# A change to a kernel

A Trainium2 kernel in raw Bass. Each change is traced through the code before it is run; then its result is given, and at the end why.

## The inputs

From the reference program:

~~~python
kernel_name = 'mk_decoder_postln_d4_seqx_r8_060aa7'
~~~

The reference program's inputs, by name, type and shape:

~~~text
x: float32 [32, 128, 128]
ctx_1024: float32 [32, 77, 128]
mask_SxS2_fk1: float32 [128, 77]
mask_BxSxS2_ik0: int32 [32, 128, 77]
L0_attn_Wq: float32 [128, 128]
L0_attn_Wk: float32 [128, 128]
L0_attn_Wv: float32 [128, 128]
L0_attn_Wo: float32 [128, 128]
L0_xattn_Wq1: float32 [8, 128, 16]
L0_xattn_Wk1: float32 [8, 128, 16]
L0_xattn_Wv1: float32 [8, 128, 16]
L0_xattn_Wo1: float32 [128, 128]
L0_xattn_Wq2: float32 [8, 128, 16]
L0_xattn_Wk2: float32 [8, 128, 16]
L0_xattn_Wv2: float32 [8, 128, 16]
L0_xattn_Wo2: float32 [128, 128]
L0_xattn_E1: float32 [64, 128]
L0_xattn_D1: float32 [128, 64]
L0_xattn_E2: float32 [64, 128]
L0_xattn_D2: float32 [128, 64]
L0_xattn_g1: float32 [128]
L0_xattn_b1: float32 [128]
L0_xattn_g2: float32 [128]
L0_xattn_b2: float32 [128]
L0_xattn_g3: float32 [128]
L0_xattn_b3: float32 [128]
L0_ffn_Wr: float32 [128, 32]
L0_ffn_br: float32 [32]
L0_ffn_Wg_s: float32 [128, 64]
L0_ffn_bg_s: float32 [64]
L0_ffn_Wu_s: float32 [128, 64]
L0_ffn_bu_s: float32 [64]
L0_ffn_Wd_s: float32 [64, 128]
L0_ffn_bd_s: float32 [128]
L0_ffn_Wg: float32 [32, 128, 64]
L0_ffn_bg: float32 [32, 64]
L0_ffn_Wu: float32 [32, 128, 64]
L0_ffn_bu: float32 [32, 64]
L0_ffn_Wd: float32 [32, 64, 128]
L0_ffn_bd: float32 [32, 128]
L1_attn_w_q: float32 [16, 128, 64]
L1_attn_w_k: float32 [16, 128, 64]
L1_attn_w_v: float32 [16, 128, 64]
L1_attn_w_o: float32 [1024, 128]
L1_xattn_Wq: float32 [128, 128]
L1_xattn_bq: float32 [128]
L1_xattn_Wk: float32 [128, 128]
L1_xattn_bk: float32 [128]
L1_xattn_Wv: float32 [128, 128]
L1_xattn_bv: float32 [128]
L1_xattn_Wo: float32 [128, 128]
L1_xattn_bo: float32 [128]
L1_ffn_w1_w: float32 [512, 128]
L1_ffn_w1_s: float32 [512]
L1_ffn_w2_w: float32 [512, 128]
L1_ffn_w2_s: float32 [512]
L1_ffn_h1_w: float32 [512, 512]
L1_ffn_h1_s: float32 [512]
L1_ffn_h2_w: float32 [512, 512]
L1_ffn_h2_s: float32 [512]
L1_ffn_w3_w: float32 [128, 512]
L1_ffn_w3_s: float32 [128]
L2_attn_Wq: float32 [128, 128]
L2_attn_bq: float32 [128]
L2_attn_Wk: float32 [128, 128]
L2_attn_bk: float32 [128]
L2_attn_Wv: float32 [128, 128]
L2_attn_bv: float32 [128]
L2_attn_Wp: float32 [128, 128]
L2_attn_bp: float32 [128]
L2_xattn_Wq: float32 [128, 128]
L2_xattn_bq: float32 [128]
L2_xattn_Wk: float32 [128, 128]
L2_xattn_bk: float32 [128]
L2_xattn_Wv: float32 [128, 128]
L2_xattn_bv: float32 [128]
L2_xattn_Wo: float32 [128, 128]
L2_xattn_bo: float32 [128]
L2_ffn_gate_W: float32 [8, 128]
L2_ffn_w1_e: float32 [8, 128, 512]
L2_ffn_w3_e: float32 [8, 128, 512]
L2_ffn_w2_e: float32 [8, 512, 128]
L2_ffn_w1_s: float32 [8, 128, 64]
L2_ffn_w3_s: float32 [8, 128, 64]
L2_ffn_w2_s: float32 [8, 64, 128]
L3_attn_Wq: float32 [128, 128]
L3_attn_bq: float32 [128]
L3_attn_Wk: float32 [128, 128]
L3_attn_bk: float32 [128]
L3_attn_Wv: float32 [128, 128]
L3_attn_bv: float32 [128]
L3_attn_Wo: float32 [128, 128]
L3_attn_bo: float32 [128]
L3_attn_rel_emb: float32 [511, 8]
L3_xattn_Wq: float32 [128, 128]
L3_xattn_Wk: float32 [128, 128]
L3_xattn_Wv: float32 [128, 128]
L3_xattn_Wo: float32 [128, 128]
L3_ffn_integration_weight: float32 [128]
L3_ffn_mu: float32 [128]
L3_ffn_router_w1: float32 [128, 32]
L3_ffn_router_b1: float32 [32]
L3_ffn_router_w2: float32 [32, 8]
L3_ffn_router_b2: float32 [8]
L3_ffn_halt_w1: float32 [128, 32]
L3_ffn_halt_b1: float32 [32]
L3_ffn_halt_w2: float32 [32, 1]
L3_ffn_halt_b2: float32 [1]
L3_ffn_expert_w1: float32 [8, 256, 64]
L3_ffn_expert_b1: float32 [8, 64]
L3_ffn_expert_w2: float32 [8, 64, 384]
L3_ffn_expert_b2: float32 [8, 384]
L3_ffn_shared_w1: float32 [256, 64]
L3_ffn_shared_b1: float32 [64]
L3_ffn_shared_w2: float32 [64, 384]
L3_ffn_shared_b2: float32 [384]
L3_ffn_shared_weight: float32 []
L3_ffn_refine_w1: float32 [128, 256]
L3_ffn_refine_b1: float32 [256]
L3_ffn_refine_w2: float32 [256, 128]
L3_ffn_refine_b2: float32 [128]
~~~

## The kernel

This version passes the check below. Parts that the changes do not touch are left out, as marked.

~~~python
from contextlib import ExitStack
import numpy as np
import concourse.bass as bass
from concourse import mybir
F32 = mybir.dt.float32
BF16 = mybir.dt.bfloat16
I32 = mybir.dt.int32
U32 = mybir.dt.uint32
ALU = mybir.AluOpType
ACT = mybir.ActivationFunctionType
AX = mybir.AxisListType
ENG = mybir.EngineType
P = 128
NB = 4
# ... lines 15 to 21 left out
L0A, L0X, L0F, L1A, L1X, L1F, L2A, L2X, L2F, L3A, L3X, L3F = range(12)
LN_KEYS = [L0A, "x1", "x2", "x3", L0X, L0F, L1A, L1X, L1F, L2A, L2X, L2F, L3A, L3X, L3F]
# ... lines 24 to 26 left out
TURNS = ([(k, g) for k in ("in", L0A, "x1") for g in range(NG)] + [("x2", 0), (L0X, 0), ("x2", 1), (L0X, 1)]
# ... lines 28 to 30 left out
        self.sem = sem
# ... lines 32 to 34 left out
def build(nc, dram, cols, out, steps):
    ctx = ExitStack()
    with ctx:
        def sb(name, shape, dt=F32):
            return ctx.enter_context(nc.sbuf_tensor(name, shape, dt))
        ps = ctx.enter_context(nc.psum_tensor("ps", [P, 8, T], F32))
# ... lines 41 to 50 left out
        xT = [sb(f"xT{g}", [P, T]) for g in G]
# ... lines 52 to 68 left out
        def W(L, name, rows=P):
            o, r, c = cols[L][name]
            t = w_first[L] if L in (L0A, L0X) else (w_even if L % 2 == 0 else w_odd)
            return t[0:r, o:o + c]
# ... lines 73 to 86 left out
        w_loaded = {L: signal(f"weights_loaded_{L}", []) for L in range(2, 12)}
# ... lines 88 to 94 left out
        res_ready = signal("residual_ready", [("x1", 0), ("x3", 0), ("x1", 1), ("x3", 1), ("x2", 0), ("x2", 1)]
                           + pairs([L1X, L2A, L2X, L3A]))
        sub_ready = signal("sublayer_result", SUBS)
        xT_psum = signal("transposed_state", TURNS)
        xT_ready = signal("xT_ready", TURNS)
        layer_done = signal("sublayer_products_done", list(range(12)))
        def bank(k):
            return ps[:, k, :]
        def bcast(a, n):
            return a.rearrange("p (m o) -> p m o", o=1).to_broadcast([a.shape[0], a.shape[1], n])
        def each_sequence(row):
            return row.rearrange("p (o d) -> p o d", o=1).to_broadcast([P, NB, P])
        def pe_turn_state(pe, key, g):
            if key == "in":
                pe.wait_ge(x_loaded.sem, 16 * NG)
            else:
                pe.wait_ge(x_ready.sem, x_ready[key, g])
            for b in range(NB):
                mm = nc.tensor.transpose(ps[:, 6 + g, b * P:(b + 1) * P], src_of(key)[g][:, b, :], ident)
            mm.then_inc(xT_psum.sem, 1)
        def src_of(key):
            return y_tok if key in ("x1", "x2") else x_tok
        def act_copy_state(act, key, g, out, **kw):
            act.wait_ge(xT_psum.sem, xT_psum[key, g])
            nc.scalar.activation(out, bank(6 + g), ACT.Identity, **kw).then_inc(xT_ready.sem, 1)
# ... lines 120 to 127 left out
        def dve_normalise(dve, key, g, out):
            dve.wait_ge(rstd_ready.sem, rstd_ready[key, g])
            for b in range(NB):
                i = nc.vector.tensor_scalar(out[:, b, :], y_tok[g][:, b, :], mean_var[g][:, b, 0:1],
                                            rstd[g][:, b:b + 1], ALU.subtract, ALU.mult)
            i.then_inc(x_ready.sem, 1)
        def dve_sum(dve, key, g, residual=None, twice=False):
            dve.wait_ge(sub_ready.sem, sub_ready[key, g])
            res = x_tok[g] if residual is None else residual
            if key in ("x2", "x3", L1X, L2A, L2X, L3A):
# ... lines 138 to 183 left out
        def pe_l0a(pe):
# ... lines 185 to 199 left out
            def project_heads(g):
# ... lines 201 to 204 left out
                if g:
                    pe_turn_state(pe, L0A, 0)
# ... lines 207 to 211 left out
            for g in G:
                pe_turn_state(pe, "in", g)
            pe.wait_ge(xT_ready.sem, xT_ready["in", 1])
# ... lines 215 to 230 left out
        def act_l0a(act):
            def elu_parts(j):
# ... lines 233 to 235 left out
                nc.scalar.activation(a_ex[j % 2], ps[:, 7, 0:2 * P], ACT.Relu, scale=-1.0)
# ... lines 237 to 239 left out
                nc.scalar.activation(a_ex[j % 2], a_ex[j % 2], ACT.Exp, scale=-1.0).then_inc(a_elu.sem, 1)
            for g in G:
                act_copy_state(act, "in", g, xT[g][:, :])
# ... lines 243 to 249 left out
            act_copy_state(act, L0A, 0, xT[0][:, :])
        def dve_l0a(dve):
# ... lines 252 to 256 left out
            def heads(j):
# ... lines 258 to 267 left out
                nc.vector.tensor_reduce(a_den[u], a_kq[u].rearrange("p (h d) -> p h d", d=8), AX.X, ALU.add)
                nc.vector.tensor_reduce(a_num[u], a_pr[u].rearrange("p (n d) -> p n d", d=8), AX.X, ALU.add)
# ... lines 270 to 272 left out
                nc.vector.reciprocal(a_den[u], a_den[u])
                nc.vector.drain()
                nc.vector.tensor_tensor(a_o[g][:, b, :].rearrange("p (h e) -> p h e", e=8),
                                        a_num[u].rearrange("p (h e) -> p h e", e=8), bcast(a_den[u], 8), ALU.mult)\
# ... lines 277 to 330 left out
        def pe_l0x(pe):
# ... lines 332 to 334 left out
            def project(n, j):
                g, b = divmod(j, NB)
                if b == 0:
                    if n == 0 and g:
                        pe_turn_state(pe, L0A, g)
                    key = L0A if n == 0 else "x1"
                    if n == 1:
                        pe_turn_state(pe, "x1", g)
                    pe.wait_ge(xT_ready.sem, xT_ready[key, g])
# ... lines 344 to 382 left out
            def hidden(g):
                pe.wait_ge(xT_ready.sem, xT_ready["x2", g])
# ... lines 385 to 394 left out
            for i in range(len(X2) + 2):
# ... lines 396 to 403 left out
                if i == 14:
                    pe_turn_state(pe, "x2", 0)
# ... lines 406 to 410 left out
            pe_turn_state(pe, "x2", 1)
# ... lines 412 to 414 left out
        def act_l0x(act):
            act.wait_ge(x_fold.sem, 1)
            nc.scalar.activation(x_M[0], ps[:, 4, 0:P], ACT.Copy)
            nc.scalar.activation(x_M[1], ps[:, 4, P:2 * P], ACT.Copy, scale=0.5).then_inc(x_M_ready.sem, 1)
            def ffn_state(g):
                act_copy_state(act, "x2", g, x_yT[g], scale=W(L0X, "g2c"), bias=W(L0X, "b2c"))
            def ffn_gate(g):
                act.wait_ge(x_hp.sem, x_hp[g])
                nc.scalar.activation(x_th[g], bank(4 + g), ACT.Tanh, scale=0.5).then_inc(x_tn.sem, 1)
            def copy_state(n, g):
                if n == 0:
                    act_copy_state(act, L0A, g, xT[g][:, :])
                else:
                    act_copy_state(act, "x1", g, x_yT[g], scale=W(L0X, "g1c"), bias=W(L0X, "b1c"))
            for i, (n, j) in enumerate(X2):
# ... lines 430 to 432 left out
                nc.scalar.activation(x_D[j % 2], x_D[j % 2], ACT.Exp, scale=0.5).then_inc(x_exp.sem, 1)
# ... lines 434 to 446 left out
        def dve_l0x(dve):
            def shift(n, j):
# ... lines 449 to 454 left out
                if n == 0:
# ... lines 456 to 458 left out
                    nc.vector.tensor_reduce(m[:, 0:8], d[:, 0:8, :], AX.X, ALU.max)
                    nc.vector.tensor_reduce(m[:, 8:16], s[:, 8:16, :], AX.X, ALU.max)
                    nc.vector.drain()
                    nc.vector.tensor_tensor(d[:, 0:8, :], d[:, 0:8, :], bcast(m[:, 0:8], 16), ALU.subtract)
                    i = nc.vector.tensor_tensor(d[:, 8:16, :], s[:, 8:16, :], bcast(m[:, 8:16], 16), ALU.subtract)
                else:
                    nc.vector.tensor_reduce(m, s, AX.X, ALU.max)
                    nc.vector.drain()
                    i = nc.vector.tensor_tensor(d, s, bcast(m, 16), ALU.subtract)
                i.then_inc(x_shift.sem, 1)
            def soft(n, j):
# ... lines 470 to 472 left out
                nc.vector.tensor_reduce(m, d, AX.X, ALU.add)
                nc.vector.drain()
                nc.vector.reciprocal(m, m)
                nc.vector.drain()
                nc.vector.tensor_tensor(d, d, bcast(m, 16), ALU.mult).then_inc(x_sm.sem, 1)
# ... lines 478 to 551 left out
        def split3(src, dst):
            nc.vector.tensor_copy(dst[:, :, 0, :], src)
            nc.vector.drain()
            nc.vector.tensor_tensor(src, src, dst[:, :, 0, :], ALU.subtract)
            nc.vector.drain()
            nc.vector.tensor_copy(dst[:, :, 1, :], src)
            nc.vector.drain()
            nc.vector.tensor_tensor(src, src, dst[:, :, 1, :], ALU.subtract)
            nc.vector.drain()
            return nc.vector.tensor_copy(dst[:, :, 2, :], src)
# ... lines 562 to 594 left out
        def pe_l0f_route(pe, g):
            if g == 0:
                pe.wait_ge(w_loaded[L0F].sem, 16)
            pe_turn_state(pe, L0X, g)
            pe.wait_ge(xT_ready.sem, xT_ready[L0X, g])
# ... lines 600 to 657 left out
        def act_affinity(act, g):
            act.wait_ge(f_bias.sem, f_bias[g])
            nc.scalar.activation(f_rep[g], f_lg[g], ACT.Tanh, scale=0.5).then_inc(f_tanh.sem, 1)
        def act_l0f_affinity(act):
            act_copy_state(act, L0X, 0, xT[0][:, :])
            act_affinity(act, 0)
        def act_l0f(act):
            def weights(g):
                act.wait_ge(f_turn.sem, f_turn[g])
                nc.scalar.activation(f_wT3[g], bank(4 + g)[0:96, 0:T // 2].bitcast(BF16), ACT.Copy)\
                    .then_inc(f_wc.sem, 1)
            for i, (g, p) in enumerate(FP):
                rows = P if p < 16 else 64
                if p == 0:
                    weights(g)
                if i == 5:
                    act_copy_state(act, L0X, 1, xT[1][:, :])
# ... lines 675 to 693 left out
        def dve_l0f_weights(dve, g):
# ... lines 695 to 702 left out
            nc.vector.tensor_reduce(f_sum[g], f_top[g], AX.X, ALU.add)
# ... lines 704 to 707 left out
            nc.vector.reciprocal(f_sum[g], f_sum[g])
            nc.vector.tensor_tensor(f_lg[g], f_lg[g], f_rep[g], ALU.mult)
            nc.vector.drain()
            nc.vector.tensor_tensor(f_lg[g], f_lg[g], bcast(f_sum[g], 32), ALU.mult)
            nc.vector.drain()
            split3(f_lg[g], f_w3[g]).then_inc(f_split.sem, 1)
        def dve_l0f(dve):
            dve.wait_ge(w_loaded[L0F].sem, 16)
            nc.vector.tensor_copy(f_bdf, W(L0F, "bd", 96))
            nc.vector.drain()
            split3(f_bdf.rearrange("p (o d) -> p o d", o=1), f_bd3.rearrange("p (o s) d -> p o s d", o=1))\
# ... lines 719 to 776 left out
        def pe_l1a(pe):
            pe.wait_ge(w_loaded[L1A].sem, 16)
# ... lines 779 to 841 left out
            pe_turn_state(pe, L0F, 0)
            pe.wait_ge(xT_ready.sem, xT_ready[L0F, 0])
            values(0)
            project(0)
            for i in range(NU + 4):
# ... lines 847 to 852 left out
                if i == 5:
                    pe_turn_state(pe, L0F, 1)
                    pe.wait_ge(xT_ready.sem, xT_ready[L0F, 1])
# ... lines 856 to 863 left out
                if i == NU + 1:
                    pe.wait_ge(b_sub.sem, b_sub[NU - 1])
                    pe_context_part(pe, L1X, "k")
                if i == NU + 2:
                    pe_context_queries(pe, L1X, 0)
                if i == NU + 3:
                    pe_context_part(pe, L1X, "v")
# ... lines 871 to 873 left out
        def act_l1a(act):
# ... lines 875 to 888 left out
            act_copy_state(act, L0F, 0, xT[0][:, :])
            values(0)
            project(0)
            for i in range(NU + 5):
# ... lines 893 to 897 left out
                if i < NU:
                    act.wait_ge(b_sub.sem, b_sub[i])
                    nc.scalar.activation(b_P[i % 3], b_P[i % 3], ACT.Exp, scale=0.125).then_inc(b_exp.sem, 1)
                if i == 5:
                    act_copy_state(act, L0F, 1, xT[1][:, :])
# ... lines 903 to 912 left out
                if i == NU + 2:
                    act_context_part(act, L1X, "k")
                    act_copy_state(act, L1A, 0, xT[0][:, :])
            result(1)
            act_context_part(act, L1X, "v")
        def dve_l1a(dve):
            def less_max(i):
                dve.wait_ge(b_sc.sem, b_sc[i])
                if i >= 3:
                    dve.wait_ge(b_pt.sem, b_pt[i - 3])
                s = ps[:, 0:2, :].rearrange("p o (m k) -> p (o m) k", k=P)
                nc.vector.tensor_reduce(b_max[i % 2], s, AX.X, ALU.max)
                nc.vector.drain()
                nc.vector.tensor_tensor(b_P[i % 3], s, bcast(b_max[i % 2], P), ALU.subtract).then_inc(b_sub.sem, 1)
            def sums(i):
                dve.wait_ge(b_exp.sem, b_exp[i])
                nc.vector.tensor_reduce(b_sum[i % 3], b_P[i % 3], AX.X, ALU.add)
                nc.vector.drain()
                nc.vector.reciprocal(b_sum[i % 3], b_sum[i % 3]).then_inc(b_rs.sem, 1)
# ... lines 932 to 936 left out
            for i in range(NU + 5):
                if i < NU:
                    less_max(i)
# ... lines 940 to 949 left out
                if i == 14:
                    dve_context_columns(dve, L1X)
                    dve_sum(dve, L1A, 0, twice=True)
            dve_context_queries(dve, L1X, 0)
            dve_norm(dve, L1A, 1, twice=True)
        def pool_l1a(pool):
            pool_context_zero(pool, L1X)
            for i in range(NU):
                pool.wait_ge(b_rs.sem, b_rs[i])
                nc.gpsimd.tensor_tensor(b_P[i % 3], b_P[i % 3], bcast(b_sum[i % 3], P), ALU.mult).then_inc(b_nm.sem, 1)
# ... lines 960 to 962 left out
        SMALL = [L1X, L2X, L3A, L3X]
# ... lines 964 to 966 left out
        cl = [(L, w, g) for L in (L1X, L2X, L3X) for w in "kv" for g in G]
# ... lines 968 to 975 left out
        c_sub = signal("c_less_max", us)
# ... lines 977 to 1019 left out
        PREV = {L1X: L1A, L2X: L2A, L3A: L2F, L3X: L3A}
# ... lines 1021 to 1031 left out
                mm = nc.tensor.transpose(ps[0:nk, 4 + h // 4, (h % 4) * P:(h % 4 + 1) * P], m["P"][u % 3][:, h, :],
                                         ident)
# ... lines 1034 to 1057 left out
        def act_exp(act, L, u, scale):
            act.wait_ge(c_sub.sem, c_sub[L, u])
            p = CB[L]["P"][u % 3]
            nc.scalar.activation(p, p, ACT.Exp, scale=scale).then_inc(c_exp.sem, 1)
# ... lines 1062 to 1072 left out
        def dve_less_max(dve, L, u):
# ... lines 1074 to 1081 left out
            if L in (L2X, L3X):
                j = u // 2
                neg = m["neg"][:, j if L == L3X else 0, :].rearrange("p (r k) -> p r k", r=1).to_broadcast([P, 4, KC])
                scale = float(np.float32(8.0) ** np.float32(0.5 if L == L3X else -0.5))
                for o in range(2):
                    nc.vector.scalar_tensor_tensor(out=p4[:, o, :, :], in0=s[:, o, :, :], scalar=scale, in1=neg,
                                                   op0=ALU.mult, op1=ALU.add)
                nc.vector.drain()
                nc.vector.tensor_reduce(mx, p, AX.X, ALU.max)
                nc.vector.drain()
                i = nc.vector.tensor_tensor(p, p, bcast(mx, m["nk"]), ALU.subtract)
            else:
                nc.vector.tensor_reduce(mx.rearrange("p (o r) -> p o r", o=2), s, AX.X, ALU.max)
                nc.vector.drain()
                i = nc.vector.tensor_tensor(p4, s, mx.rearrange("p (o r q) -> p o r q", o=2, q=1)
                                            .to_broadcast([P, 2, 4, m["nk"]]), ALU.subtract)
            i.then_inc(c_sub.sem, 1)
        def dve_sums(dve, L, u):
            m = CB[L]
            dve.wait_ge(c_exp.sem, c_exp[L, u])
            nc.vector.tensor_reduce(m["sum"][u % 3], m["P"][u % 3], AX.X, ALU.add)
            nc.vector.drain()
            nc.vector.reciprocal(m["sum"][u % 3], m["sum"][u % 3]).then_inc(c_rs.sem, 1)
# ... lines 1105 to 1111 left out
        def pool_probs(pool, L, u):
            m = CB[L]
            pool.wait_ge(c_rs.sem, c_rs[L, u])
            nc.gpsimd.tensor_tensor(m["P"][u % 3], m["P"][u % 3], bcast(m["sum"][u % 3], m["nk"]), ALU.mult)\
                .then_inc(c_nm.sem, 1)
        def pe_context_part(pe, L, w):
            for g in G:
                if w == "k":
                    if g == 0:
                        pe.wait_ge(w_loaded[L].sem, 16)
# ... lines 1122 to 1130 left out
        def act_context_part(act, L, w):
# ... lines 1132 to 1134 left out
            for g in G:
                act.wait_ge(c_kvp.sem, c_kvp[L, w, g])
                if w == "k":
                    for r in range(4):
                        kw = {} if L == L3X else {"bias": m["bk"][:, r:r + 1]}
                        i = nc.scalar.activation(m["k"][g][:, :, r, :],
                                                 ps[:, g, 0:NB * KC].rearrange("p (b k) -> p b k", b=NB),
                                                 ACT.Identity, scale=C("res4")[:, r:r + 1], **kw)
# ... lines 1143 to 1146 left out
        def dve_context_columns(dve, L):
            m = CB[L]
            dve.wait_ge(w_loaded[L].sem, 16)
            if L != L3X:
                nc.vector.tensor_scalar(m["bk"], C("res4"), W(L, "bk"), None, ALU.mult)
            if L == L2X:
# ... lines 1153 to 1164 left out
        def pe_context_queries(pe, L, g):
            pe_turn_state(pe, PREV[L], g)
            pe.wait_ge(xT_ready.sem, xT_ready[PREV[L], g])
# ... lines 1168 to 1175 left out
        def pe_context(L):
            m = CB[L]
            def run(pe):
                def scores(u):
                    j, half = divmod(u, 2)
                    g, b = divmod(j, NB)
                    if u == 0:
                        pe.wait_ge(c_vc.sem, c_vc[L, 1])
                    if u % 8 == 0:
                        pe.wait_ge(c_qc.sem, c_qc[L, g])
                    if u >= 2:
                        pe.wait_ge(c_sub.sem, c_sub[L, u - 2])
                    for i in range(2):
                        r = 32 * (2 * half + i)
                        mm = nc.tensor.matmul(ps[:, 2 * (u % 2) + i, 0:4 * KC], m["q"][g][r:r + 32, b * P:(b + 1) * P],
                                              m["k"][g][r:r + 32, b, :, :], start=True, stop=True,
                                              tile_position=(r, 0))
                    mm.then_inc(c_sc.sem, 1)
                if L == L2X:
                    pe_context_queries(pe, L, 0)
                for i in range(16 + 3):
                    if i == 5:
                        pe_context_queries(pe, L, 1)
                    if i < 16:
                        scores(i)
                    if 0 <= i - 3:
                        pe_heads(pe, L, i - 3)
                    if 0 <= i - 2 < 16:
# ... lines 1204 to 1209 stand in the diff
        def act_context(L):
            m = CB[L]
            scale = float(1.0 / np.sqrt(np.float32(8.0))) if L == L1X else 1.0
            def run(act):
                if L == L2X:
                    act_copy_state(act, L2A, 0, xT[0][:, :])
                for i in range(16 + 2):
                    if i == 5:
                        act_copy_state(act, PREV[L], 1, xT[1][:, :])
                    if i < 16:
                        act_exp(act, L, i, scale)
                    if 0 <= i - 2:
# ... lines 1222 to 1228 stand in the diff
            def run(dve):
                if L == L2X:
                    dve_context_queries(dve, L, 0)
                for i in range(16 + 2):
                    if i == 6:
                        dve_context_queries(dve, L, 1)
                    if i < 16:
                        dve_less_max(dve, L, i)
                    if i == 14:
                        dve_normalise(dve, L, 0, x_tok[0])
                    if 0 <= i - 1 < 16:
                        dve_sums(dve, L, i - 1)
                    if 0 <= i - 2:
# ... lines 1242 to 1247 stand in the diff
            m = CB[L]
            def run(pool):
                if L != L3X:
                    pool_add_bias(pool, L, PREV[L], 0, W(L, "bo"))
                for u in U:
                    if u == 7 and L != L3X:
                        pool_add_bias(pool, L, PREV[L], 1, W(L, "bo"))
                    pool_probs(pool, L, u)
                    if u == 12:
                        pool_rstd(pool, L, 0)
                pool_rstd(pool, L, 1)
            return run
        c = Carve(1)
        g_h = [c.take(4 * T).rearrange("p (c t) -> p c t", c=4) for g in G]
        g_y = [c.take(4 * T).rearrange("p (c t) -> p c t", c=4) for g in G]
        g_th = [c.take(T) for _ in range(2)]
        g_t = c.take(T)
        g_sT = [c.take(T) for g in G]
        g_s1h = c.take(4)
        g_s12 = c.take(4)
        GC = [(g, c) for g in G for c in range(4)]
        g_const = signal("g_scales", [0])
        g_gu = signal("g_gate_up", GC)
        g_tanh = signal("g_tanh", GC)
        g_in = signal("g_gated", GC)
        g_mm = signal("g_hidden_products", [(s, g, c) for s in range(2) for (g, c) in GC])
# ... lines 1274 to 1291 stand in the diff
                    if c == 0 and s == 0:
                        pe.wait_ge(g_in.sem, g_in[g, 3])
                    elif c == 0:
                        pe.wait_ge(g_gelu.sem, g_gelu[s - 1, g, 3])
                    if n >= 2:
                        pe.wait_ge(g_gelu.sem, n - 1)
                    for k in range(4):
                        mm = nc.tensor.matmul(bank(4 + n % 2), W(L1F, w)[:, k * T + c * P:k * T + (c + 1) * P],
                                              src[g][:, k, :], start=(k == 0), stop=(k == 3))
                    mm.then_inc(g_mm.sem, 1)
            for g in G:
                pe.wait_ge(g_gelu.sem, g_gelu[1, g, 3])
                for k in range(4):
                    mm = nc.tensor.matmul(bank(6 + g), W(L1F, "w3")[:, k * P:(k + 1) * P], g_h[g][:, k, :],
                                          start=(k == 0), stop=(k == 3))
                mm.then_inc(g_acc.sem, 1)
# ... lines 1308 to 1322 stand in the diff
                    nc.scalar.activation(dst[g][:, c, :], bank(4 + c % 2), ACT.Gelu, scale=W(L1F, w + "s")[:, c:c + 1])\
                        .then_inc(g_gelu.sem, 1)
# ... lines 1325 to 1336 stand in the diff
                                               op0=ALU.add, op1=ALU.mult)
                nc.vector.drain()
                nc.vector.scalar_tensor_tensor(out=g_h[g][:, c, :], in0=g_t, scalar=g_s12[:, c:c + 1],
                                               in1=bank(2 + i % 2), op0=ALU.mult, op1=ALU.mult).then_inc(g_in.sem, 1)
                nc.vector.drain()
            for g in G:
                dve_norm(dve, L1F, g)
        def pool_l1f(pool):
            for g in G:
                pool_rstd(pool, L1F, g)
        c = Carve(0)
        d_q = [c.take(T) for g in G]
        d_kv = [c.take(NB * 2 * P).rearrange("p (b w d) -> p b w d", b=NB, w=2) for g in G]
        d_e = [c.take(T) for g in G]
        d_f = [c.take(T) for g in G]
        d_KV = [c.take(T) for g in G]
        d_oT = [c.take(T) for g in G]
        d_pr = signal("d_projected", [(w, g) for g in G for w in ("q", "kv")])
        d_min = signal("d_min", [(w, g) for g in G for w in "qk"])
        d_exp = signal("d_exp", [(w, g) for g in G for w in "qk"])
        d_feat = signal("d_features", list(G))
        d_kvp = signal("d_kv_products", list(G))
        d_blk = signal("d_kv_blocks", list(G))
        d_op = signal("d_heads", list(G))
        d_oc = signal("d_heads_copied", list(G))
        def pe_l2a(pe):
            pe.wait_ge(w_loaded[L2A].sem, 16)
            for g in G:
                pe_turn_state(pe, L1F, g)
                pe.wait_ge(xT_ready.sem, xT_ready[L1F, g])
# ... lines 1367 to 1384 left out
            pe_context_part(pe, L2X, "k")
# ... lines 1386 to 1391 left out
            pe_context_part(pe, L2X, "v")
            nc.tensor.drain().then_inc(layer_done.sem, 1)
        def act_l2a(act):
            for g in G:
                act_copy_state(act, L1F, g, xT[g][:, :])
            for g in G:
                for w, buf in (("q", d_e[g]), ("k", d_f[g])):
                    act.wait_ge(d_min.sem, d_min[w, g])
                    nc.scalar.activation(buf, buf, ACT.Exp).then_inc(d_exp.sem, 1)
# ... lines 1401 to 1403 left out
            for w in "kv":
                act_context_part(act, L2X, w)
        def dve_l2a(dve):
            dve.wait_ge(w_loaded[L2A].sem, 16)
# ... lines 1408 to 1431 left out
            dve_context_columns(dve, L2X)
            for g in G:
                dve_norm(dve, L2A, g)
        def pool_l2a(pool):
            pool_context_zero(pool, L2X)
            for g in G:
                pool_add_bias(pool, L2A, L1F, g, W(L2A, "bo"))
# ... lines 1439 to 1441 left out
        e_lg = [c.take(NB * 8).rearrange("p (b e) -> p b e", b=NB) for g in G]
        e_top = [c.take(NB * 8).rearrange("p (b e) -> p b e", b=NB) for g in G]
        e_idx = [c.take(NB * 8).bitcast(U32).rearrange("p (b e) -> p b e", b=NB) for g in G]
        e_idf = [c.take(NB * 8).rearrange("p (b e) -> p b e", b=NB) for g in G]
        e_sel = [c.take(NB * 16).rearrange("p (s b e) -> p s b e", s=2, b=NB) for g in G]
        e_m = [c.take(NB) for g in G]
        e_w3 = [c.take(NB * 12).bitcast(BF16).rearrange("p (b s e) -> p b s e", b=NB, s=3) for g in G]
# ... lines 1449 to 1454 left out
        EX = [(g, e) for g in G for e in range(8)]
        e_route = signal("e_logits", list(G))
        e_sub = signal("e_logits_less_max", list(G))
        e_exp = signal("e_exp", list(G))
        e_split = signal("e_weights_split", list(G))
        e_turn = signal("e_weights_turned", list(G))
        e_wc = signal("e_weights_copied", list(G))
        e_sp = signal("e_weights_spread", EX)
        e_xs = signal("e_state_weighted", EX)
        e_gu = signal("e_gate_up", EC)
        e_silu = signal("e_silu", EC)
        e_hid = signal("e_hidden", EC)
        e_down = signal("e_down", EC)
        e_copied = signal("e_result_copied", list(G))
        def top_two(lg, top, idx, idf, sel):
            for b in range(NB):
                nc.vector.max(top[:, b, :], lg[:, b, :])
            nc.vector.drain()
            for b in range(NB):
                nc.vector.max_index(idx[:, b, :], top[:, b, :], lg[:, b, :])
            nc.vector.drain()
            nc.vector.tensor_copy(idf, idx)
            nc.vector.drain()
            iota = C("iota8").rearrange("p (o e) -> p o e", o=1).to_broadcast([P, NB, 8])
            for k in range(2):
                i = nc.vector.tensor_tensor(sel[:, k, :, :], idf[:, :, k:k + 1].to_broadcast([P, NB, 8]), iota,
# ... lines 1481 to 1497 stand in the diff
                    mm = nc.tensor.transpose(bank(5)[0:24, 0:T // 2].bitcast(BF16)[:, b * P:(b + 1) * P],
                                             e_w3[g][:, b, :, :].rearrange("p s e -> p (s e)"), ident_bf[:, :])
                mm.then_inc(e_turn.sem, 1)
            def spread(g, e):
                if e == 0:
                    pe.wait_ge(e_wc.sem, e_wc[g])
                if (g, e) > (0, 0):
                    pe.wait_ge(e_xs.sem, e_xs[g, e] - 1)
                nc.tensor.matmul(bank(4), expand8[:, e * P:(e + 1) * P], e_wT3[g], start=True, stop=True)\
                    .then_inc(e_sp.sem, 1)
            def gate_up(i):
                g, n = EC[i]
                if i >= 2:
                    pe.wait_ge(e_hid.sem, i - 1)
                if n < 32:
                    w1, w3 = W(L2F, "w1")[:, n * P:(n + 1) * P], W(L2F, "w3")[:, n * P:(n + 1) * P]
                    x3 = e_xw[(n // 4) % 2]
                    if n % 4 == 0:
                        pe.wait_ge(e_xs.sem, e_xs[g, n // 4])
                else:
                    m = n - 32
                    w1, w3 = W(L2F, "w1s")[:, m * P:(m + 1) * P], W(L2F, "w3s")[:, m * P:(m + 1) * P]
                    x3 = xT[g][:, :]
                nc.tensor.matmul(bank(i % 2), w1, xT[g][:, :], start=True, stop=True)
                nc.tensor.matmul(bank(2 + i % 2), w3, x3, start=True, stop=True).then_inc(e_gu.sem, 1)
            def down(i):
                g, n = EC[i]
# ... lines 1525 to 1531 stand in the diff
                gate_up(i)
                if i >= 1:
                    down(i - 1)
# ... lines 1535 to 1541 stand in the diff
                    spread(1, 0)
                if i == 39:
                    pe_turn_result(pe, L2F, 0, e_copied, e_sT)
# ... lines 1545 to 1568 stand in the diff
                if i >= 2:
                    act.wait_ge(e_hid.sem, i - 1)
                nc.scalar.activation(e_sg[i % 2], bank(i % 2), ACT.Silu).then_inc(e_silu.sem, 1)
# ... lines 1572 to 1599 stand in the diff
                    k = EX.index((g, e)) - 2
# ... lines 1601 to 1614 stand in the diff
                if n < 32:
                    j = nc.vector.tensor_tensor(e_h[i % 2], bank(2 + i % 2), e_sg[i % 2], ALU.mult)
                else:
                    j = nc.vector.scalar_tensor_tensor(out=e_h[i % 2], in0=bank(2 + i % 2), scalar=0.0625,
                                                       in1=e_sg[i % 2], op0=ALU.mult, op1=ALU.mult)
                j.then_inc(e_hid.sem, 1)
                if n < 32 and n % 4 == 1 and n // 4 + 1 < 8:
                    weighted(g, n // 4 + 1)
                if i == 34:
                    weighted(1, 0)
                if i == 40:
                    dve_sum(dve, L2F, 0)
                if i == 41:
                    dve_normalise(dve, L2F, 0, x_tok[0])
            dve_norm(dve, L2F, 1)
        def pool_l2f(pool):
            for g in G:
                pool_rstd(pool, L2F, g)
        R = CB[L3A]
        RB = 32
        r_q = signal("r_queries_spread", range(8))
        r_mm = signal("r_position_terms", range(RB))
        r_ea = signal("r_terms_low", range(RB // 2))
        r_ed = signal("r_terms_high", range(RB // 2))
        r_k = signal("r_keys", list(G))
        r_v = signal("r_values", list(G))
        def pe_l3a(pe):
            pe.wait_ge(w_loaded[L3A].sem, 16)
            for g in G:
                pe_turn_state(pe, L2F, g)
                pe.wait_ge(xT_ready.sem, xT_ready[L2F, g])
# ... lines 1646 to 1665 left out
            def scores(u):
# ... lines 1667 to 1672 left out
                if u >= 2:
                    pe.wait_ge(c_sub.sem, c_sub[L3A, u - 2])
# ... lines 1675 to 1683 left out
            for i in range(16 + 3):
# ... lines 1685 to 1692 left out
                if i == 16:
                    pe.wait_ge(c_sub.sem, c_sub[L3A, 15])
# ... lines 1695 to 1704 left out
        def act_l3a(act):
            for g in G:
                act_copy_state(act, L2F, g, xT[g][:, :])
            act.wait_ge(c_mask.sem, c_mask[L3A])
            for g in G:
                act.wait_ge(r_k.sem, r_k[g])
                for r in range(4):
                    i = nc.scalar.activation(R["k"][g][:, :, r, :], bank(4 + g).rearrange("p (b k) -> p b k", b=NB),
                                             ACT.Identity, scale=R["rs"][:, r:r + 1], bias=R["bk"][:, r:r + 1])
# ... lines 1714 to 1724 left out
            for i in range(16 + 2):
# ... lines 1726 to 1731 left out
                if i == 17:
                    act_context_part(act, L3X, "k")
                    act_copy_state(act, L3A, 0, xT[0][:, :])
            act_heads(act, L3A, 1)
            act_context_part(act, L3X, "v")
        def dve_l3a(dve):
            dve.wait_ge(w_loaded[L3A].sem, 16)
# ... lines 1739 to 1778 left out
        def pool_l3a(pool):
            pool.wait_ge(layer_done.sem, layer_done[L2F])
            for g in G:
                nc.gpsimd.memset(R["v"][g], 0.0).then_inc(c_zero.sem, 1)
            for g in G:
                pool_add_bias(pool, L3A, L2F, g, W(L3A, "bo"))
# ... lines 1785 to 1852 left out
        def pe_l3f(pe):
            pe.wait_ge(w_loaded[L3F].sem, 16)
# ... lines 1855 to 1937 left out
            for g in G:
                if g == 1:
                    pe.wait_ge(i_taken.sem, i_taken["router", 0])
                pe_turn_state(pe, L3X, g)
                pe.wait_ge(xT_ready.sem, xT_ready[L3X, g])
# ... lines 1943 to 1976 left out
        def act_l3f(act):
# ... lines 1978 to 1986 left out
            def halt(s):
                take(("halt", s), i_th[ST[s][0]], f=ACT.Tanh, scale=0.5, bias=i_hb)
            def gates(s, j):
# ... lines 1990 to 1997 left out
                nc.scalar.activation(i_sp[q % 2], i_sp[q % 2], ACT.Exp, scale=-1.0)
# ... lines 1999 to 2001 left out
                nc.scalar.activation(i_tg[q % 2], bank(o + 2), ACT.Tanh, scale=0.5).then_inc(i_act.sem, 1)
                if it:
                    act.wait_ge(i_ctl.sem, i_ctl[q, 0])
                    nc.scalar.activation(i_ta[q % 2], bank(o), ACT.Tanh, scale=0.5).then_inc(i_act.sem, 1)
            def refine(g):
                for k in range(2):
                    take(("refine", g, k), i_h[g][k], f=ACT.Gelu, bias=W(L3F, "fb1")[:, k:k + 1])
                take(("refine", g, 2), i_res[g], f=ACT.Identity, scale=W(L3F, "iw"), bias=i_iwb)
            act.wait_ge(w_loaded[L3F].sem, 16)
            nc.scalar.activation(i_mix[:, 0:1], W(L3F, "sw"), ACT.Tanh, scale=0.5)
            for g in G:
                act_copy_state(act, L3X, g, xT[g][:, :])
                take(("router", g), i_rh[g], 32, f=ACT.Gelu, bias=W(L3F, "rb1", 32))
            for g in G:
                act.wait_ge(i_less.sem, i_less[g])
                nc.scalar.activation(i_lg[g], i_lg[g], ACT.Exp).then_inc(i_exp.sem, 1)
# ... lines 2018 to 2045 left out
        def dve_l3f(dve):
            dve.wait_ge(w_loaded[L3F].sem, 16)
# ... lines 2048 to 2051 left out
            def split_biases():
                nc.vector.tensor_copy(i_b2f, W(L3F, "eb2", 24))
                nc.vector.drain()
                split3(i_b2f.rearrange("p (o d) -> p o d", o=1), i_b2.rearrange("p (o s) d -> p o s d", o=1))
# ... lines 2056 to 2064 left out
            def less_max(g):
                dve.wait_ge(i_logit.sem, i_logit[g])
                rb2 = W(L3F, "rb2").rearrange("p (o e) -> p o e", o=1).to_broadcast([P, NB, 8])
                nc.vector.tensor_tensor(i_lg[g], ps[:, 3 * g, 0:32].rearrange("p (b e) -> p b e", b=NB), rb2, ALU.add)
                nc.vector.drain()
                nc.vector.tensor_reduce(i_m[g], i_lg[g], AX.X, ALU.max)
                nc.vector.drain()
                nc.vector.tensor_tensor(i_lg[g], i_lg[g], bcast(i_m[g], 8), ALU.subtract).then_inc(i_less.sem, 1)
            def select(g):
                dve.wait_ge(i_exp.sem, i_exp[g])
                nc.vector.tensor_reduce(i_m[g], i_lg[g], AX.X, ALU.add)
# ... lines 2076 to 2078 left out
                nc.vector.reciprocal(i_m[g], i_m[g])
# ... lines 2080 to 2082 left out
                nc.vector.tensor_tensor(i_lg[g], i_lg[g], bcast(i_m[g], 8), ALU.mult)
                nc.vector.drain()
                top_two(i_lg[g], i_top[g], i_idx[g], i_idf[g], i_one[g])
# ... lines 2086 to 2088 left out
                nc.vector.tensor_reduce(i_m[g], i_top[g][:, :, 0:2], AX.X, ALU.add)
                nc.vector.drain()
                nc.vector.reciprocal(i_m[g], i_m[g])
# ... lines 2092 to 2094 left out
                nc.vector.tensor_tensor(i_top[g], i_top[g], bcast(i_m[g], 8), ALU.mult)
                nc.vector.drain()
                split3(i_top[g], i_s3[g][2]).then_inc(i_sel.sem, 1)
            def to_mean(g):
                nc.vector.tensor_scalar(i_d[g], xT[g][:, :], W(L3F, "mu"), -2.0, ALU.subtract, ALU.mult)
# ... lines 2100 to 2143 left out
            for g in G:
                less_max(g)
# ... lines 2146 to 2193 left out
        for L, fs in ((L0X, (pe_l0x, act_l0x, dve_l0x, pool_l0x)), (L0F, (pe_l0f, act_l0f, dve_l0f, pool_l0f)),
                      (L1A, (pe_l1a, act_l1a, dve_l1a, pool_l1a)),
                      (L1X, (pe_context(L1X), act_context(L1X), dve_context(L1X), pool_context(L1X))),
                      (L1F, (pe_l1f, act_l1f, dve_l1f, pool_l1f)), (L2A, (pe_l2a, act_l2a, dve_l2a, pool_l2a)),
                      (L2X, (pe_context(L2X), act_context(L2X), dve_context(L2X), pool_context(L2X))),
                      (L2F, (pe_l2f, act_l2f, dve_l2f, pool_l2f)), (L3A, (pe_l3a, act_l3a, dve_l3a, pool_l3a)),
# ... lines 2200 to 2221 left out
        with nc.Fori(0, steps) as step:
            with nc.Block() as block:
                @block.sync
                def _(sp):
# ... lines 2226 to 2235 left out
                    for L in range(2, last):
# ... lines 2237 to 2241 left out
                        sp.dma_start(t[:, 0:cols[L]["_width"]], dram[f"w{L}"]).then_inc(w_loaded[L].sem, 16)
                    for g in G:
                        k = [L0A, L0X, L0F, L1A, L1X, L1F, L2A, L2X, L2F, L3A, L3X, L3F][last - 1]
# ... lines 2245 to 2266 left out
def arrange(inp):
# ... lines 2268 to 2322 left out
    def scale(n):
        return f[n].reshape(-1, P).T
    packs[5] = [("w1", chunks("L1_ffn_w1_w")), ("w2", chunks("L1_ffn_w2_w")), ("h1", chunks("L1_ffn_h1_w")),
                ("h2", chunks("L1_ffn_h2_w")), ("w3", chunks("L1_ffn_w3_w")),
                *[(f"{n}s", scale(f"L1_ffn_{n}_s")) for n in ("w1", "w2", "h1", "h2", "w3")]]
# ... lines 2328 to 2337 left out
    packs[8] = [("gate", T_("L2_ffn_gate_W")), ("w1", experts("L2_ffn_w1_e")), ("w3", experts("L2_ffn_w3_e")),
                ("w2", down("L2_ffn_w2_e")), ("w1s", experts("L2_ffn_w1_s")), ("w3s", experts("L2_ffn_w3_s")),
# ... lines 2340 to 2392 left out
~~~

## The check

Each version is built for the chip and then run in the instruction-level simulator with its race detector on. The run must end, and the outputs must be finite and agree with the reference within bounds. A version can fail by a data race, a semaphore race, a deadlock, NaN or inf, wrong values, a read of memory that it has not written, or a refusal by the build. The simulator fills memory that was never written with NaN and refuses most reads of bytes that still belong to an earlier tile.

## Change 1, to the kernel above

~~~diff
--- before.py
+++ after.py
@@ -1204,6 +1204,14 @@
                         pe_probs_turn(pe, L, i - 2)
                     if i == 12:
                         pe_project_heads(pe, L, 0)
+                    if i == 16 and L == L2X:
+                        pe_l2f_route(pe, 0)
+                    if i == 16 and L == L1X:
+                        pe_turn_state(pe, L1X, 0)
+                    if i == 17 and L == L1X:
+                        pe_l1f_gate_up(pe, 0)
+                if L == L1X:
+                    pe_l1f_gate_up(pe, 1)
                 pe_project_heads(pe, L, 1)
                 nc.tensor.drain().then_inc(layer_done.sem, 1)
             return run
@@ -1222,7 +1230,16 @@
                         act_turned(act, L, i - 2)
                     if i == 11:
                         act_heads(act, L, 0)
+                    if i == 17 and L == L1X:
+                        act_copy_state(act, L1X, 0, xT[0][:, :])
+                    if i == 17 and L == L2X:
+                        act_copy_state(act, L2X, 0, xT[0][:, :])
                 act_heads(act, L, 1)
+                if L == L1X:
+                    for n in range(2):
+                        act_l1f_tanh(act, n)
+                if L == L2X:
+                    act_l2f_exps(act, 0)
             return run
         def dve_context(L):
             m = CB[L]
@@ -1242,6 +1259,11 @@
                         dve_turned(dve, L, i - 2)
                     if i == 13:
                         dve_sum(dve, L, 0)
+                    if i == 15 and L == L1X:
+                        dve_l1f_scales(dve)
+                if L == L2X:
+                    dve_l2f_less_max(dve, 0)
+                    dve_l2f_weights(dve, 0)
                 dve_norm(dve, L, 1)
             return run
         def pool_context(L):
@@ -1274,18 +1296,25 @@
         g_gelu = signal("g_gelu", [(s, g, c) for s in range(2) for (g, c) in GC])
         g_acc = signal("g_result", list(G))
         g_copied = signal("g_result_copied", list(G))
+        def pe_l1f_gate_up(pe, i):
+            g, c = GC[i]
+            if i == 0:
+                pe.wait_ge(w_loaded[L1F].sem, 16)
+                pe.wait_ge(c_sub.sem, c_sub[L1X, 15])
+            if c == 0:
+                pe.wait_ge(xT_ready.sem, xT_ready[L1X, g])
+            if i >= 2:
+                pe.wait_ge(g_in.sem, i - 1)
+            for k, w in ((0, "w1"), (2, "w2")):
+                mm = nc.tensor.matmul(bank(k + i % 2), W(L1F, w)[:, c * P:(c + 1) * P], xT[g][:, :],
+                                      start=True, stop=True)
+            mm.then_inc(g_gu.sem, 1)
         def pe_l1f(pe):
-            pe.wait_ge(w_loaded[L1F].sem, 16)
             for i, (g, c) in enumerate(GC):
-                if c == 0:
-                    pe_turn_state(pe, L1X, g)
-                    pe.wait_ge(xT_ready.sem, xT_ready[L1X, g])
                 if i >= 2:
-                    pe.wait_ge(g_in.sem, i - 1)
-                for k, w in ((0, "w1"), (2, "w2")):
-                    mm = nc.tensor.matmul(bank(k + i % 2), W(L1F, w)[:, c * P:(c + 1) * P], xT[g][:, :],
-                                          start=True, stop=True)
-                mm.then_inc(g_gu.sem, 1)
+                    if c == 0:
+                        pe_turn_state(pe, L1X, g)
+                    pe_l1f_gate_up(pe, i)
             for s, (w, src) in enumerate((("h1", g_h), ("h2", g_y))):
                 for i, (g, c) in enumerate(GC):
                     n = 8 * s + i
@@ -1308,15 +1337,20 @@
             for g in G:
                 pe_turn_result(pe, L1F, g, g_copied, g_sT)
             nc.tensor.drain().then_inc(layer_done.sem, 1)
+        def act_l1f_tanh(act, i):
+            g, c = GC[i]
+            if i == 0:
+                act.wait_ge(g_const.sem, 1)
+            act.wait_ge(g_gu.sem, g_gu[g, c])
+            if i >= 2:
+                act.wait_ge(g_in.sem, i - 1)
+            nc.scalar.activation(g_th[i % 2], bank(i % 2), ACT.Tanh, scale=g_s1h[:, c:c + 1]).then_inc(g_tanh.sem, 1)
         def act_l1f(act):
-            act.wait_ge(g_const.sem, 1)
             for i, (g, c) in enumerate(GC):
-                if c == 0:
-                    act_copy_state(act, L1X, g, xT[g][:, :])
-                act.wait_ge(g_gu.sem, g_gu[g, c])
                 if i >= 2:
-                    act.wait_ge(g_in.sem, i - 1)
-                nc.scalar.activation(g_th[i % 2], bank(i % 2), ACT.Tanh, scale=g_s1h[:, c:c + 1]).then_inc(g_tanh.sem, 1)
+                    if c == 0:
+                        act_copy_state(act, L1X, g, xT[g][:, :])
+                    act_l1f_tanh(act, i)
             for s, (w, dst) in enumerate((("h1", g_y), ("h2", g_h))):
                 for g, c in GC:
                     act.wait_ge(g_mm.sem, g_mm[s, g, c])
@@ -1325,12 +1359,13 @@
             for g in G:
                 act.wait_ge(g_acc.sem, g_acc[g])
                 nc.scalar.activation(g_sT[g], bank(6 + g), ACT.Identity, scale=W(L1F, "w3s")).then_inc(g_copied.sem, 1)
-        def dve_l1f(dve):
+        def dve_l1f_scales(dve):
             dve.wait_ge(w_loaded[L1F].sem, 16)
             nc.vector.tensor_scalar(g_s1h, W(L1F, "w1s"), 0.5, None, ALU.mult)
             nc.vector.drain()
             nc.vector.tensor_tensor(g_s12, g_s1h, W(L1F, "w2s"), ALU.mult)
             nc.vector.drain().then_inc(g_const.sem, 1)
+        def dve_l1f(dve):
             for i, (g, c) in enumerate(GC):
                 dve.wait_ge(g_tanh.sem, g_tanh[g, c])
                 nc.vector.scalar_tensor_tensor(out=g_t, in0=g_th[i % 2], scalar=1.0, in1=bank(i % 2),
@@ -1481,17 +1516,18 @@
                                             ALU.is_equal)
             nc.vector.drain()
             return i
+        def pe_l2f_route(pe, g):
+            if g == 0:
+                pe.wait_ge(w_loaded[L2F].sem, 16)
+            pe_turn_state(pe, L2X, g)
+            pe.wait_ge(xT_ready.sem, xT_ready[L2X, g])
+            if g:
+                pe.wait_ge(e_xs.sem, e_xs[0, 0])
+            for b in range(NB):
+                mm = nc.tensor.matmul(ps[:, 6 - g, 8 * b:8 * b + 8], xT[g][:, b * P:(b + 1) * P], W(L2F, "gate"),
+                                      start=True, stop=True)
+            mm.then_inc(e_route.sem, 1)
         def pe_l2f(pe):
-            pe.wait_ge(w_loaded[L2F].sem, 16)
-            def route(g):
-                pe_turn_state(pe, L2X, g)
-                pe.wait_ge(xT_ready.sem, xT_ready[L2X, g])
-                if g:
-                    pe.wait_ge(e_xs.sem, e_xs[0, 0])
-                for b in range(NB):
-                    mm = nc.tensor.matmul(ps[:, 5, 8 * b:8 * b + 8], xT[g][:, b * P:(b + 1) * P], W(L2F, "gate"),
-                                          start=True, stop=True)
-                mm.then_inc(e_route.sem, 1)
             def turn_weights(g):
                 pe.wait_ge(e_split.sem, e_split[g])
                 for b in range(NB):
@@ -1525,7 +1561,6 @@
                 pe.wait_ge(e_hid.sem, i + 1)
                 w = W(L2F, "w2")[:, n * P:(n + 1) * P] if n < 32 else W(L2F, "w2s")[:, (n - 32) * P:(n - 31) * P]
                 nc.tensor.matmul(bank(6 + g), w, e_h[i % 2], start=(n == 0), stop=(n == 35)).then_inc(e_down.sem, 1)
-            route(0)
             turn_weights(0)
             spread(0, 0)
             for i, (g, n) in enumerate(EC):
@@ -1535,7 +1570,7 @@
                 if n < 32 and n % 4 == 1 and n // 4 + 1 < 8:
                     spread(g, n // 4 + 1)
                 if i == 8:
-                    route(1)
+                    pe_l2f_route(pe, 1)
                 if i == 30:
                     turn_weights(1)
                 if i == 34:
@@ -1545,24 +1580,22 @@
             down(len(EC) - 1)
             pe_turn_result(pe, L2F, 1, e_copied, e_sT)
             nc.tensor.drain().then_inc(layer_done.sem, 1)
+        def act_l2f_exps(act, g):
+            act.wait_ge(e_sub.sem, e_sub[g])
+            nc.scalar.activation(e_lg[g], e_lg[g], ACT.Exp).then_inc(e_exp.sem, 1)
         def act_l2f(act):
-            def exps(g):
-                act.wait_ge(e_sub.sem, e_sub[g])
-                nc.scalar.activation(e_lg[g], e_lg[g], ACT.Exp).then_inc(e_exp.sem, 1)
             def weights(g):
                 act.wait_ge(e_turn.sem, e_turn[g])
                 nc.scalar.activation(e_wT3[g], bank(5)[0:24, 0:T // 2].bitcast(BF16), ACT.Copy).then_inc(e_wc.sem, 1)
             def result(g):
                 act.wait_ge(e_down.sem, e_down[g, 35])
                 nc.scalar.activation(e_sT[g], bank(6 + g), ACT.Copy).then_inc(e_copied.sem, 1)
-            act_copy_state(act, L2X, 0, xT[0][:, :])
-            exps(0)
             weights(0)
             for i, (g, n) in enumerate(EC):
                 if i == 9:
                     act_copy_state(act, L2X, 1, xT[1][:, :])
                 if i == 14:
-                    exps(1)
+                    act_l2f_exps(act, 1)
                 if i == 32:
                     weights(1)
                 act.wait_ge(e_gu.sem, e_gu[g, n])
@@ -1572,28 +1605,28 @@
                 if i == 37:
                     result(0)
             result(1)
+        def dve_l2f_less_max(dve, g):
+            dve.wait_ge(e_route.sem, e_route[g])
+            lgp = ps[:, 6 - g, 0:32].rearrange("p (b e) -> p b e", b=NB)
+            nc.vector.tensor_reduce(e_m[g], lgp, AX.X, ALU.max)
+            nc.vector.drain()
+            nc.vector.tensor_tensor(e_lg[g], lgp, bcast(e_m[g], 8), ALU.subtract).then_inc(e_sub.sem, 1)
+        def dve_l2f_weights(dve, g):
+            dve.wait_ge(e_exp.sem, e_exp[g])
+            nc.vector.tensor_reduce(e_m[g], e_lg[g], AX.X, ALU.add)
+            nc.vector.drain()
+            nc.vector.reciprocal(e_m[g], e_m[g])
+            nc.vector.drain()
+            nc.vector.tensor_tensor(e_lg[g], e_lg[g], bcast(e_m[g], 8), ALU.mult)
+            nc.vector.drain()
+            top_two(e_lg[g], e_top[g], e_idx[g], e_idf[g], e_sel[g])
+            nc.vector.tensor_tensor(e_sel[g][:, 0, :, :], e_sel[g][:, 0, :, :], e_sel[g][:, 1, :, :], ALU.add)
+            nc.vector.drain()
+            nc.vector.scalar_tensor_tensor(out=e_lg[g], in0=e_lg[g], scalar=0.5, in1=e_sel[g][:, 0, :, :],
+                                           op0=ALU.mult, op1=ALU.mult)
+            nc.vector.drain()
+            split3(e_lg[g], e_w3[g]).then_inc(e_split.sem, 1)
         def dve_l2f(dve):
-            def less_max(g):
-                dve.wait_ge(e_route.sem, e_route[g])
-                lgp = ps[:, 5, 0:32].rearrange("p (b e) -> p b e", b=NB)
-                nc.vector.tensor_reduce(e_m[g], lgp, AX.X, ALU.max)
-                nc.vector.drain()
-                nc.vector.tensor_tensor(e_lg[g], lgp, bcast(e_m[g], 8), ALU.subtract).then_inc(e_sub.sem, 1)
-            def weights(g):
-                dve.wait_ge(e_exp.sem, e_exp[g])
-                nc.vector.tensor_reduce(e_m[g], e_lg[g], AX.X, ALU.add)
-                nc.vector.drain()
-                nc.vector.reciprocal(e_m[g], e_m[g])
-                nc.vector.drain()
-                nc.vector.tensor_tensor(e_lg[g], e_lg[g], bcast(e_m[g], 8), ALU.mult)
-                nc.vector.drain()
-                top_two(e_lg[g], e_top[g], e_idx[g], e_idf[g], e_sel[g])
-                nc.vector.tensor_tensor(e_sel[g][:, 0, :, :], e_sel[g][:, 0, :, :], e_sel[g][:, 1, :, :], ALU.add)
-                nc.vector.drain()
-                nc.vector.scalar_tensor_tensor(out=e_lg[g], in0=e_lg[g], scalar=0.5, in1=e_sel[g][:, 0, :, :],
-                                               op0=ALU.mult, op1=ALU.mult)
-                nc.vector.drain()
-                split3(e_lg[g], e_w3[g]).then_inc(e_split.sem, 1)
             def weighted(g, e):
                 dve.wait_ge(e_sp.sem, e_sp[g, e])
                 if (g, e) >= (0, 2):
@@ -1601,14 +1634,12 @@
                     g2, e2 = EX[k]
                     dve.wait_ge(e_gu.sem, e_gu[g2, 4 * e2 + 3])
                 nc.vector.tensor_tensor(e_xw[e % 2], bank(4), xT[g][:, :], ALU.mult).then_inc(e_xs.sem, 1)
-            less_max(0)
-            weights(0)
             weighted(0, 0)
             for i, (g, n) in enumerate(EC):
                 if i == 12:
-                    less_max(1)
+                    dve_l2f_less_max(dve, 1)
                 if i == 18:
-                    weights(1)
+                    dve_l2f_weights(dve, 1)
                 dve.wait_ge(e_silu.sem, e_silu[g, n])
                 if i >= 2:
                     dve.wait_ge(e_down.sem, i - 1)
~~~

### Trace

1. Inventory of the hunks.
- PE context: at i == 16 L2X calls `pe_l2f_route(pe, 0)` (bank 6, xT_psum, xT_ready, e_route). L1X calls `pe_turn_state(pe, L1X, 0)` at 16, `pe_l1f_gate_up(pe, 0)` at 17 (banks 0 and 2), and gate_up 1 (banks 1 and 3) after the loop.
- ACT context: at i == 17 the copy of bank 6 to `xT[0]` for L1X or L2X. After `act_heads(act, L, 1)`, tanh 0 and 1 (g_th, g_tanh) or `act_l2f_exps` (e_lg, e_exp).
- DVE context: `dve_l1f_scales` at i == 15 (g_s1h, g_s12, g_const). For L2X, less_max(0) and weights(0) after the loop (e_m, e_lg, e_split).
- L1F functions: gate_up, tanh and scales are factored out, and trips 0 and 1 move out of L1F.
- L2F functions: route, exps, less_max and weights are factored out, with the router bank now 6 - g instead of 5.

2. L1X on PE. Is the state available at i == 16? `pe_turn_state(pe, L1X, 0)` waits for `x_ready[L1X, 0]`. DVE gives it at i == 14, through `dve_normalise`, after `rstd_ready`. Pool issues `pool_rstd(pool, L, 0)` after probabilities 12, which need `dve_sums` 12, issued at DVE i = 13. The sum at DVE i = 13 needs the projection that PE issues at i = 12. `dve_less_max` 14 needs scores 14, issued at PE i = 14. Nothing in this chain needs PE beyond i = 14, so the turn proceeds.

3. L1X handshake with ACT. PE at 16 only issues the transpose and goes on. At 17 it issues `pe_probs_turn(pe, L, 15)` first, then gate_up 0 waits for `xT_ready[L1X, 0]`. ACT at 17 does `act_turned(act, L, 15)`, then `act_copy_state(act, L1X, 0, ...)`. The probability turn that ACT may need is ahead of the PE wait, so this side advances.

4. L1X banks. gate_up 0 writes banks 0 and 2; gate_up 1 writes 1 and 3. Scores 14 used banks 0 and 1, scores 15 used 2 and 3. The line `pe.wait_ge(c_sub.sem, c_sub[L1X, 15])` covers the DVE reads of both, since the increments come in unit order. Tanh 0 waits for g_const, raised by DVE at i = 15 and dependent only on the L1F weights. L1F is layer 5 and takes `w_odd`, L1X is layer 4 and takes `w_even`, so the two weight sets do not share a buffer. The SP wait that guards the load is left out.

5. L1F remainder. For i = 2..7 PE and ACT call the helpers; c == 0 recurs at i = 4, where `pe_turn_state(pe, L1X, 1)` and its ACT copy stand. DVE still walks all eight of `GC`, matching the eight g_tanh increments (two early, six late). The last trip waits for g_in >= 6. Counts agree.

6. L2X banks. Route(0) writes bank 6 columns 0:32 after `xT_ready[L2X, 0]`, thus after ACT's read of bank 6. The next writer, down for g = 0, waits for e_hid, which DVE raises after its less_max reads. Route(1) writes bank 5 after e_xs[0, 0], which follows e_wc and ACT's read of bank 5. `6 - g` is used on both the writing and the reading side. No collision appears here.

7. L2X handshake: does the waiting inside the route agree with ACT's position? PE at i = 16 runs, in order: `pe_heads` 13, `pe_probs_turn` 14, then `pe_l2f_route(pe, 0)`. That function contains
`pe_turn_state(pe, L2X, g)` and then
`pe.wait_ge(xT_ready.sem, xT_ready[L2X, g])`.
The turn itself can issue by the chain of step 2. The second wait needs the increment of `act_copy_state(act, L2X, 0, xT[0][:, :])`.

8. ACT for L2X issues that copy under `if i == 17`, after the block `if 0 <= i - 2: ... act_turned(act, L, i - 2)`, so after `act_turned(act, L2X, 15)`. The helper's body is left out. Its role is to move turned probabilities of unit u out of PSUM, and `pe_probs_turn(pe, L, i - 2)` makes unit 15 at PE i = 17. The transposes fill banks 4 and 5 (`4 + h // 4`), and both `act_turned` and `dve_turned` are called for every u, which fits one bank each.

9. Could ACT pass unit 15 early? Only if the hidden body skipped u = 15 or did not wait for its turn. If it waits, ACT stands at i = 17 for a transpose that PE issues at i = 17, while PE stands at i = 16 for the copy ACT issues after it. The Trainium skill's PSUM page states that ACT's queue is strict FIFO, so the copy cannot pass the blocked work. PE's wait likewise keeps its later transposes back; only LDWEIGHTS is pulled ahead.

10. Does anyone else raise xT_ready? Every increment comes from `act_copy_state`. Before L2X's copy the count is at `xT_ready[L2A, 1]`, one short. Nothing in DVE or Pool frees the cycle: `dve_turned` 15 also waits on PE. Contrast step 3, where the wait stood after turn 15.

11. Remaining L2X places. Exps(0) after `act_heads(act, L, 1)` and DVE weights(0) before `dve_norm(dve, L, 1)` form no second cycle: PE's heads 15 at i = 18 need nothing from them. The Carve placement of the e_ and g_ buffers against context buffers is left out and cannot be judged.

12. Weighing. The cycle PE i = 16 (xT_ready[L2X, 0]) -> ACT i = 17 copy -> `act_turned` 15 -> PE i = 17 `pe_probs_turn` 15 holds on every schedule, given that the hidden helper waits for its unit. A hidden buffer overlap in L1X would be met earlier, but no printed line shows one. The forecast is a deadlock in L2X.

Verdict before the run: it deadlocks (chance of passing: 12 in 100).

### Result

The version deadlocked.

~~~text
DeadlockException: Deadlock detected!
simulate(): machine quiescent with 22 timeline(s) still parked — deadlock:
  Core 0: PE waits for ACT, ACT waits for PE.
  The program has branches, so an instruction said to be still to come may never run.
  Core 0: PE is stuck at I-2613 (Matmult, kernel.py:1527): xT_ready (Sem122) is 20 and must be >= 21. ACT I-4607 (Activation, kernel.py:119) adds 1 on each pass of its loop, and ACT is stuck in that loop at I-5419; 27 more instructions would add to it.
  Core 0: ACT is stuck at I-5419 (EventSemaphore, just before kernel.py:1067): c_probs_turned (Sem193) is 31 and must be >= 32. PE I-1636 (Matmult, kernel.py:1032) adds 1 on each pass of its loop, and PE is stuck in that loop at I-2613; 63 more instructions would add to it.
  Core 0: SP is stuck at I-149 (EventSemaphore, just before kernel.py:2273): sublayer_products_done (Sem123) is 7 and must be >= 8. PE I-252 (Drain, just before kernel.py:332) adds 1 on each pass of its loop, and PE is stuck in that loop at I-2613; 11 
~~~

## Trying a fix

Steps 7 to 10 found this cycle. PE at I-2613 has `xT_ready` 20 and needs 21, turn `(L2X, 0)`; ACT at I-5419 has `c_probs_turned` 31 and needs 32, unit 15. The route must follow that turn, so its guard becomes 17. SP is only held behind PE.

~~~diff
--- before.py
+++ after.py
@@ -1205,5 +1205,5 @@
                     if i == 12:
                         pe_project_heads(pe, L, 0)
-                    if i == 16 and L == L2X:
+                    if i == 17 and L == L2X:
                         pe_l2f_route(pe, 0)
                     if i == 16 and L == L1X:
~~~

At i == 17 PE issues probability turn 15 before the route waits, so ACT can finish unit 15 and make its copy. Heads 15 then follow at i == 18, and the early exponential and weights wait on nothing later than that. Counts stay the same. The remaining risk is a second fault that the deadlock hid: the `e_` buffers may overlap context buffers still in use, or bank 6 may meet left-out work. Chance of passing: 80 in 100.

The patched version passed the check.

The pass bears out the forecast: the cycle is gone and no hidden fault showed, including the feared buffer overlap, in this one simulator run (the patched version was not run on a chip). The patch cures the fault and keeps the route hoisted into L2X. It gives up issuing the state transposes one trip earlier, which the split used for L1X (turn at 16, wait at 17) would keep; that split was not tried. No other printed place shows the slip.

## Why change 1 failed

The rule comes from the code: each engine's stream stops at its wait, so whatever the other engine needs before its answering increment has to be issued ahead of that wait. Before the change, the route stood in `pe_l2f` and ACT's copy in `act_l2f`, both after the L2X loops, so every probability turn preceded the wait. The Trainium skill's page on debugging hangs counts unsatisfiable semaphore waits as a cause, so a chip would hang too (not run).

The trace in hindsight. Steps 7 to 10 decided it, and they hold. Steps 8 and 9 inferred that the left-out body of `act_turned` waits for its unit; the message confirms this. Step 10's remark that `dve_turned` 15 waits on PE also rested on left-out lines, and the message does not show it. Step 3's clearance of L1X fits the result, since the run got past L1X and L1F. The Carve placement left open in step 11 caused no failure in the patched version.

To carry over. When a transpose-and-wait for the next layer is hoisted into a software-pipelined loop, check that every PE item ACT needs before the answering copy is issued ahead of PE's wait, in the last trips above all.
